# A change to a kernel

A Trainium2 kernel in raw Bass. Each change is traced through the code before it is run; then its result is given, and at the end why.

## The inputs

From the reference program:

~~~python
kernel_name = 'mk_gnn_preln_d1_gnn_r32_28278c'
_drawn_inputs = setup_inputs
def setup_inputs(seed: int=0):
    np.random.seed(seed)
    _w = jnp.asarray
    def _rec_inputs():
        import jax
        import jax.numpy as jnp
        _gk = jax.random.key(seed)
        x = -0.0003929 + 0.9999 * jax.random.normal(jax.random.fold_in(_gk, 1), (1024, 512), jnp.float32)
        _s = jax.random.randint(jax.random.fold_in(_gk, 2), (16384,), 0, 1024, jnp.int32)
        _d = jax.random.randint(jax.random.fold_in(_gk, 3), (16384,), 0, 1024, jnp.int32)
        _loop = jnp.arange(1024, dtype=jnp.int32)
        src = jnp.concatenate([_s, _d, _loop])
        dst = jnp.concatenate([_d, _s, _loop])
        _o = jnp.argsort(dst, stable=True)
        src = src[_o]
        dst = dst[_o]
        edge_weight = jax.random.uniform(jax.random.fold_in(_gk, 13), (33792,), jnp.float32, 0.0, 0.999999)
        return (x, src, dst, edge_weight)
    x, src, dst, edge_weight = _rec_inputs()
    def _L0_gnn_setup():
        import jax, jax.numpy as jnp
        import numpy as np
        N = 1024
        E = 16384
        D = 512
        G = 512
        key = jax.random.key(seed)
        ks = jax.random.split(key, 16)
        inp = {'feat': jax.random.normal(ks[0], (N, D), jnp.float32), 'src': jax.random.randint(ks[1], (E,), 0, N, jnp.int32), 'dst': jax.random.randint(ks[2], (E,), 0, N, jnp.int32), 'adj_vals': jax.random.uniform(ks[3], (E,), jnp.float32), 'graph_ids': jnp.arange(N, dtype=jnp.int32) // (N // G), 'W0': jax.random.normal(ks[4], (D, D), jnp.float32) * 0.05, 'b0': jnp.zeros((D,), jnp.float32), 'W1': jax.random.normal(ks[5], (D, D), jnp.float32) * 0.05, 'b1': jnp.zeros((D,), jnp.float32), 'gW1': jax.random.normal(ks[6], (D, D), jnp.float32) * 0.05, 'gb1': jnp.zeros((D,), jnp.float32), 'gW2': jax.random.normal(ks[7], (D, D), jnp.float32) * 0.05, 'gb2': jnp.zeros((D,), jnp.float32), 'gW3': jax.random.normal(ks[8], (D, D), jnp.float32) * 0.05, 'gb3': jnp.zeros((D,), jnp.float32), 'gWs': jax.random.normal(ks[9], (D, D), jnp.float32) * 0.05, 'gbs': jnp.zeros((D,), jnp.float32)}
        return inp
    _L0_gnn_all = _L0_gnn_setup()
    _L0_gnn_in = {k: v for k, v in _L0_gnn_all.items() if k in ('W0', 'b0', 'W1', 'b1', 'gW1', 'gb1', 'gW2', 'gb2', 'gW3', 'gb3', 'gWs', 'gbs')}
    del _L0_gnn_all
    return {'x': x, 'src': src, 'dst': dst, 'edge_weight': edge_weight, 'L0_gnn_W0': _L0_gnn_in['W0'], 'L0_gnn_b0': _L0_gnn_in['b0'], 'L0_gnn_W1': _L0_gnn_in['W1'], 'L0_gnn_b1': _L0_gnn_in['b1'], 'L0_gnn_gW1': _L0_gnn_in['gW1'], 'L0_gnn_gb1': _L0_gnn_in['gb1'], 'L0_gnn_gW2': _L0_gnn_in['gW2'], 'L0_gnn_gb2': _L0_gnn_in['gb2'], 'L0_gnn_gW3': _L0_gnn_in['gW3'], 'L0_gnn_gb3': _L0_gnn_in['gb3'], 'L0_gnn_gWs': _L0_gnn_in['gWs'], 'L0_gnn_gbs': _L0_gnn_in['gbs']}
def setup_inputs(seed=0):
    import zlib
    import numpy as np
    out = dict(_drawn_inputs(seed))
    spreads = {'L0_gnn_b0': (0.0, 0.288),
     'L0_gnn_b1': (0.0, 0.8),
     'L0_gnn_gb1': (0.0, 0.1),
     'L0_gnn_gb2': (0.0, 0.1),
     'L0_gnn_gb3': (0.0, 0.1),
     'L0_gnn_gbs': (0.0, 0.1)}
    factors = {'edge_weight': 5.952}
    for name, (base, spread) in spreads.items():
        noise = np.random.default_rng([zlib.crc32(name.encode()), seed]).standard_normal(out[name].shape)
        drawn = base * np.exp(spread * noise) if base else spread * noise
        out[name] = jnp.asarray(drawn.astype(out[name].dtype))
    for name, factor in factors.items():
        out[name] = (out[name] * factor).astype(out[name].dtype)
    return out
~~~

## The kernel

This version passes the check below. Parts that the changes do not touch are left out, as marked.

~~~python
import concourse.bass as bass
from concourse import mybir
from contextlib import ExitStack
F32 = mybir.dt.float32
BF16 = mybir.dt.bfloat16
I32 = mybir.dt.int32
U32 = mybir.dt.uint32
ALU = mybir.AluOpType
ACT = mybir.ActivationFunctionType
AX_X = mybir.AxisListType.X
F16 = mybir.dt.float16
F32R = mybir.dt.float32r
P = 128
def gnn_block(nc, x, src, dst, edge_weight, W0, b0, W1, b1, gW1, gb1, gW2, gb2, gW3, gb3, gWs, gbs, out):
    N, D = x.shape
    E = src.shape[0]
    MT = N // P
    FT = D // P
    WIN = 8
    NW = N // WIN
    CH = 3
    CAP = CH * P
    KEYS = WIN * MT
    NG = N // P
    NH = 2 * NG
    HD = P // 2
    HC = HD // WIN * CH
    EP = E // P
    BLK = 24
    NB = EP // BLK
    Q = P // FT
    EPS = 1e-5
    TOP = 2.0 ** 14
    TINY = 2.0 ** -100
    LOW_AFTER = {1: [0], 2: [1], 3: [2], 4: [3], 5: [], 6: [], 7: [4, 5], 8: [], 9: [6, 7], 10: [8], 11: [9],
                 12: [10], 13: [11], 14: [12, 13], 15: [], 16: [14, 15]}
    PE_ORDER = [("product", 0), ("build", 6), ("build", 7), ("product", 1), ("build", 8), ("product", 2),
                ("build", 9), ("product", 3), ("build", 10), ("build", 11), ("product", 4), ("build", 12),
                ("build", 13), ("product", 5), ("build", 14), ("build", 15), ("product", 6), ("product", 7)]
    assert NW == P and KEYS * (HD // WIN) == 512 and EP % BLK == 0 and CAP % BLK == 0 and NG == MT == 8
    ctx = ExitStack()
    with ctx:
        def sb(name, shape, dt=F32):
            return ctx.enter_context(nc.sbuf_tensor(name, shape, dt))
        def ps(name, shape, dt=F32):
            return ctx.enter_context(nc.psum_tensor(name, shape, dt))
        def sem(name):
            return ctx.enter_context(nc.semaphore(name))
# ... lines 49 to 74 left out
        w_unscale = sb("w_unscale", [P, 1])
        S_LO, KEY, W_HI, W_LO = range(4)
        pairs = sb("pairs", [P, 4, NW * CH, 2], F16)
        oh_lo = sb("oh_lo", [P, 2, HC, P], F16)
        oh_key = sb("oh_key", [P, 2, HC, KEYS], F16)
        wkey = sb("wkey", [P, 2, 2, HC, KEYS], F16)
        at_hi = sb("at_hi", [P, 2, MT, P], F32R)
        at_lo = sb("at_lo", [P, 2, MT, P], F32R)
        c_part = sb("c_part", [P, NG, MT])
        c_sum = sb("c_sum", [P, MT])
        c_junk = sb("c_junk", [P, MT, P], F16)
# ... lines 86 to 90 left out
        ntn = sb("ntn", [P, 2, MT])
        negm = sb("negm", [P, MT])
        h0 = sb("h0", [P, 2, D])
        h0t = sb("h0t", [P, 2, D])
        sup_hi = sb("sup_hi", [P, MT, D], F32R)
        sup_lo = sb("sup_lo", [P, MT, D], F32R)
        w_sb = {k: sb(f"w_{k}", [P, FT, D]) for k in ("W0", "W1", "gW1", "gW2", "gW3")}
        b_sb = {k: sb(f"b_{k}", [1, D]) for k in ("b1", "gb1", "gb2", "gb3", "gbs")}
        b0_sb = sb("b0_sb", [2, D])
        b0_r = sb("b0_r", [2, 2, D], F32R)
        b0_t = sb("b0_t", [2, 2, D])
        h1 = sb("h1", [P, MT, D])
        col = sb("col", [P, 4, FT])
        rep = sb("rep", [P, 4, FT, Q])
        words = wkey[:, :, :, :, :].rearrange("p a b c k -> p (a b c k)")
        g_src = words[:, 0:2 * CAP].bitcast(I32)
# ... lines 107 to 122 left out
        w_gWs = w_sb["W0"]
        ps_a = ps("ps_a", [P, 2, 2, 512])
        ps_g = ps("ps_g", [P, 2, 512])
        ps_m = ps("ps_m", [P, 2, 512])
        s_dst, s_wf, s_sf, s_w0, s_b0, s_wts, s_gws = (sem(k) for k in (
            "s_dst", "s_wf", "s_sf", "s_w0", "s_b0", "s_wts", "s_gws"))
        s_x = [sem(f"s_x{k}") for k in range(MT // 2)]
        s_const, s_ident, s_ones, s_b0p, s_b0r = (sem(k) for k in ("s_const", "s_ident", "s_ones", "s_b0p", "s_b0r"))
        s_below, s_diag, s_wrep, s_cnt, s_ok, s_okcnt, s_start = (sem(k) for k in (
            "s_below", "s_diag", "s_wrep", "s_cnt", "s_ok", "s_okcnt", "s_start"))
        s_gsd, s_gw, s_edge, s_etr, s_pairs = (sem(k) for k in ("s_gsd", "s_gw", "s_edge", "s_etr", "s_pairs"))
        s_onehot, s_wk, s_built, s_athi, s_atlo, s_c = (sem(k) for k in (
            "s_onehot", "s_wk", "s_built", "s_athi", "s_atlo", "s_c"))
        s_var, s_std, s_rstd, s_h0, s_h0tp, s_h0t, s_supp, s_suphi, s_suplo = (sem(k) for k in (
            "s_var", "s_std", "s_rstd", "s_h0", "s_h0tp", "s_h0t", "s_supp", "s_suphi", "s_suplo"))
        s_agg, s_h1, s_csum, s_acc = (sem(k) for k in ("s_agg", "s_h1", "s_csum", "s_acc"))
        s_colp, s_col, s_rep, s_rowp, s_rows, s_rowsg, s_finp, s_rowsum, s_row, s_y, s_out = (sem(k) for k in (
            "s_colp", "s_col", "s_rep", "s_rowp", "s_rows", "s_rowsg", "s_finp", "s_rowsum", "s_row", "s_y", "s_out"))
# ... lines 141 to 143 left out
        NCONST = 6
        @block.sync
        def _(sp):
            sp.dma_start(dst_flat[:, :], dst.rearrange("(p e) -> p e", p=P)).then_inc(s_dst, 16)
            sp.dma_start(w_flat[:, :], edge_weight.rearrange("(p e) -> p e", p=P)).then_inc(s_wf, 16)
            xv = x.rearrange("(m p) d -> p m d", p=P)
            for m in range(0, MT, 2):
                sp.dma_start(xn[:, m:m + 2, :], xv[:, m:m + 2, :]).then_inc(s_x[m // 2], 16)
            sp.dma_start(w_sb["W0"][:, :, :], W0.rearrange("(f p) d -> p f d", p=P)).then_inc(s_w0, 16)
            for r in range(2):
                sp.dma_start(b0_sb[r:r + 1, :], b0.rearrange("(a d) -> a d", a=1)).then_inc(s_b0, 16)
            sp.wait_ge(s_gsd, 32)
            sp.wait_ge(s_gw, 16)
            sp.dma_start(src_flat[:, :], src.rearrange("(p e) -> p e", p=P)).then_inc(s_sf, 16)
            for k, v in (("b1", b1), ("gb1", gb1), ("gb2", gb2), ("gb3", gb3), ("gbs", gbs)):
                sp.dma_start(b_sb[k][:, :], v.rearrange("(a d) -> a d", a=1)).then_inc(s_wts, 16)
            for k, v in (("W1", W1), ("gW1", gW1), ("gW2", gW2), ("gW3", gW3)):
                sp.dma_start(w_sb[k][:, :, :], v.rearrange("(f p) d -> p f d", p=P)).then_inc(s_wts, 16)
            sp.wait_ge(s_supp, MT)
            sp.dma_start(w_gWs[:, :, :], gWs.rearrange("(f p) d -> p f d", p=P)).then_inc(s_gws, 16)
            ov = out.rearrange("(m p) d -> p m d", p=P)
            for m in range(MT):
                sp.wait_ge(s_y, m + 1)
                sp.dma_start(ov[:, m, :], xn[:, m, :]).then_inc(s_out, 16)
            sp.wait_ge(s_out, 16 * MT)
        @block.gpsimd
        def _(pool):
            def iota(o, pattern, mult, s):
                pool.iota(o, pattern, base=0, channel_multiplier=mult,
                          allow_small_or_imprecise_dtypes=True).then_inc(s, 1)
            iota(iota_16[:, :], [[1, P]], 0, s_const)
            pool.memset(blk_cols[:, :, 0], 1.0).then_inc(s_const, 1)
            iota(blk_cols[:, :, 1], [[0, NB]], 1, s_const)
            iota(blk_cols[:, :, 2], [[1, NB]], 0, s_const)
            pool.memset(ones_16[:, :], 1.0).then_inc(s_const, 1)
            iota(win_base[:, :], [[0, 1]], WIN, s_const)
            pool.memset(ident[:, :], 0.0).then_inc(s_ident, 1)
            pool.memset(ones_32[:, :], 1.0).then_inc(s_ident, 1)
            pool.memset(ident_16[:, :], 0.0).then_inc(s_ident, 1)
            pool.wait_ge(s_ident, 3)
            for m in (ident, ident_16):
                pool.affine_select(out=m[:, :], in_=m[:, :], compare_op=ALU.not_equal, fill=1.0, base=0,
                                   pattern=[[-1, P]], channel_multiplier=1).then_inc(s_ident, 1)
            pool.memset(node_count[:, :], float(N)).then_inc(s_ones, 1)
            pool.memset(ones_r[:, :].bitcast(F32), 1.0).then_inc(s_ones, 1)
            pool.memset(sel[:, :], 0.0).then_inc(s_ones, 1)
            pool.wait_ge(s_ones, 3)
            for f in range(FT):
                pool.memset(sel[f * Q:f * Q + 1, :], 1.0).then_inc(s_ones, 1)
            iota(row_id[:, 0:1], [[0, 1]], 1, s_b0p)
            pool.wait_ge(s_b0p, 1)
            pool.tensor_scalar(row_id[:, 1:2], row_id[:, 0:1], -1.0, 1.0, ALU.mult, ALU.add).then_inc(s_b0p, 1)
            pool.wait_ge(s_start, 2)
            for g, v, s in ((g_src, src, s_gsd), (g_dst, dst, s_gsd), (g_w, edge_weight, s_gw)):
                pool.indirect_dma_start(g, None, v.rearrange("(e one) -> e one", one=1),
                                        bass.IndirectOffsetOnAxis(ap=start[:, :], axis=0)).then_inc(s, 16)
            pool.wait_ge(s_b0, 32)
            pool.wait_ge(s_b0r, 1)
            pool.tensor_tensor(b0_t[:, 0, :], b0_sb[:, :], b0_r[:, 0, :].bitcast(F32), ALU.subtract).then_inc(s_b0p, 1)
            pool.wait_ge(s_b0p, 3)
            pool.tensor_scalar(b0_t[:, 0, :], b0_t[:, 0, :], row_id[:, 0:1], None, ALU.mult).then_inc(s_b0p, 1)
            pool.tensor_scalar(b0_t[:, 1, :], b0_r[:, 0, :].bitcast(F32), row_id[:, 1:2], None,
                               ALU.mult).then_inc(s_b0p, 1)
            pool.wait_ge(s_b0p, 5)
            pool.tensor_tensor(b0_r[:, 1, :], b0_t[:, 0, :], b0_t[:, 1, :], ALU.add).then_inc(s_b0r, 1)
            iota(iota_key[:, :], [[1, 512]], 0, s_b0p)
        @block.vector
        def _(dve):
            v = nc.vector
            chain = [0]
            def mark(ins):
                chain[0] += 1
                ins.then_inc(s_v, 1)
            def link(ins):
                mark(ins)
                dve.wait_ge(s_v, chain[0])
            def in_pairs(ap):
                return ap.rearrange("p (k two) -> p k two", two=2).unsqueeze(1)
            dve.wait_ge(s_dst, 16)
            blocks = dst_flat[:, :].rearrange("p (b e) -> p b e", e=BLK)
            mark(v.tensor_reduce(blk[:, 0, 0, :], blocks, AX_X, ALU.max))
# ... lines 225 to 251 left out
            def statistics(k):
                t = slice(k * MT // 2, (k + 1) * MT // 2)
                for m in range(k * MT // 2, (k + 1) * MT // 2):
                    if m % 2 == 0:
                        dve.wait_ge(s_x[m // 2], 16)
                    mark(v.bn_stats(stats[:, m, :], xn[:, m, :]))
                dve.wait_ge(s_v, chain[0])
                for m in range(k * MT // 2, (k + 1) * MT // 2):
                    mark(v.bn_aggr(mv[:, m, :], stats[:, m, :]))
                dve.wait_ge(s_v, chain[0])
                v.tensor_scalar(ntn[:, 0, t], mv[:, t, 1], EPS, None, ALU.add).then_inc(s_var, 1)
            def inverse_root(k):
                t = slice(k * MT // 2, (k + 1) * MT // 2)
                dve.wait_ge(s_std, k + 1)
                link(v.reciprocal(rstd[:, t], std[:, t]))
                link(v.tensor_tensor(ntn[:, 1, t], rstd[:, t], rstd[:, t], ALU.mult))
                link(v.tensor_tensor(ntn[:, 1, t], ntn[:, 1, t], ntn[:, 0, t], ALU.mult))
                link(v.tensor_scalar(ntn[:, 1, t], ntn[:, 1, t], -0.5, 1.5, ALU.mult, ALU.add))
                link(v.tensor_tensor(rstd[:, t], rstd[:, t], ntn[:, 1, t], ALU.mult))
                v.scalar_tensor_tensor(negm[:, t], mv[:, t, 0], -1.0, rstd[:, t], ALU.mult, ALU.mult).then_inc(s_rstd, 1)
# ... lines 272 to 293 left out
            def onehots(h, b, reused):
                cols = pairs[:, :, bass.ds(h * HC, HC), :]
                if reused:
                    dve.wait_ge(s_built, h - 1)
                v.tensor_tensor(oh_lo[:, b].rearrange("p c (k two) -> p c k two", two=2),
                                in_pairs(iota_16[:, :]).broadcast_to([P, HC, P // 2, 2]),
                                cols[:, S_LO].unsqueeze(2).broadcast_to([P, HC, P // 2, 2]),
                                ALU.is_equal).then_inc(s_onehot, 1)
                v.tensor_tensor(oh_key[:, b].rearrange("p c (k two) -> p c k two", two=2),
                                in_pairs(iota_16[:, 0:KEYS]).broadcast_to([P, HC, KEYS // 2, 2]),
                                cols[:, KEY].unsqueeze(2).broadcast_to([P, HC, KEYS // 2, 2]),
                                ALU.is_equal).then_inc(s_onehot, 1)
            def weighted(h, b):
                cols = pairs[:, :, bass.ds(h * HC, HC), :]
                dve.wait_ge(s_onehot, 2 * h + 2)
                for part in range(2):
                    v.tensor_tensor(wkey[:, b, part].rearrange("p c (k two) -> p c k two", two=2),
                                    oh_key[:, b].rearrange("p c (k two) -> p c k two", two=2),
                                    cols[:, W_HI + part].unsqueeze(2).broadcast_to([P, HC, KEYS // 2, 2]),
                                    ALU.mult).then_inc(s_wk, 1)
            def factors(h, b, reused=True):
                onehots(h, b, reused)
                weighted(h, b)
            def sup_low(m):
                dve.wait_ge(s_suphi, m + 1)
                v.tensor_tensor(sup_lo[:, m, :], ps_g[:, m % 2, :], sup_hi[:, m, :].bitcast(F32),
                                ALU.subtract).then_inc(s_suplo, 1)
            def at_low(h, par, b):
                dve.wait_ge(s_athi, h + 1)
                d = slice(b * HD, (b + 1) * HD)
                v.scalar_tensor_tensor(at_lo[:, par, :, d].rearrange("p s d -> p d s"),
                                       ps_a[:, par, b, :].rearrange("p (d s) -> p d s", s=MT), w_unscale[:, :],
                                       at_hi[:, par, :, d].bitcast(F32).rearrange("p s d -> p d s"),
                                       ALU.mult, ALU.subtract).then_inc(s_atlo, 1)
            def general_factors(h):
                with dve.Fori(0, EP) as e:
                    step = h * EP + e
                    dve.wait_ge(s_gen_mm, step + 1)
                    v.tensor_scalar(gen_oh, iota_16[:, :], gen_lo[:, bass.ds(e, 1)], None,
                                    ALU.is_equal).then_inc(s_gen_f, 1)
                    dve.wait_ge(s_gen_key, h + 1)
                    v.tensor_scalar(gen_rhs, iota_key[:, :], gen_key[:, bass.ds(e, 1)], w_flat[:, bass.ds(e, 1)],
                                    ALU.is_equal, ALU.mult).then_inc(s_gen_f, 1)
                dve.wait_ge(s_gen_f, 2 * (h + 1) * EP)
                v.tensor_scalar(gen_key, gen_key, -512.0, None, ALU.add).then_inc(s_gen_key, 1)
            dve.wait_ge(s_start, 2)
            order_reg = dve.value_load(flag[0:1, 0:1], min_val=0, max_val=1)
            before_branch = chain[0]
            with dve.If(order_reg == 1):
                sup_low(0)
                dve.wait_ge(s_pairs, 2)
                onehots(0, 0, False)
                inverse_root(1)
                sup_low(1)
                dve.wait_ge(s_pairs, 4)
                weighted(0, 0)
                for h in range(1, NH):
                    onehots(h, h % 2, h >= 2)
                    if h + 1 < MT:
                        sup_low(h + 1)
                    weighted(h, h % 2)
                    for done in LOW_AFTER[h]:
                        at_low(done, done // 2 % 2, done % 2)
                for done in LOW_AFTER[NH]:
                    at_low(done, done // 2 % 2, done % 2)
            with dve.Else():
                chain[0] = before_branch
                inverse_root(1)
                dve.wait_ge(s_sf, 16)
                dve.wait_ge(s_b0p, 6)
                v.tensor_scalar(gen_int[:, 0, :], src_flat[:, :], P - 1, None, ALU.bitwise_and).then_inc(s_gen_v, 1)
# ... lines 365 to 368 left out
                v.scalar_tensor_tensor(gen_key, dst_flat[:, :], float(MT), gen_int[:, 1, :],
                                       ALU.mult, ALU.add).then_inc(s_gen_key, 1)
                v.tensor_scalar(w_flat[:, :], w_flat[:, :], w_scale[:, :], None, ALU.mult).then_inc(s_gen_v, 1)
                dve.wait_ge(s_gen_v, 4)
                for m in range(MT):
                    sup_low(m)
                with dve.Fori(0, NG // 2) as p:
                    for par in range(2):
                        for b in range(2):
                            general_factors(4 * p + 2 * par + b)
                        for b in range(2):
                            at_low(4 * p + 2 * par + b, par, b)
            dve.wait_ge(s_c, NG * MT)
            v.tensor_reduce(chk[:, 0:MT], c_part[:, :, :].rearrange("p g s -> p s g"), AX_X, ALU.add).then_inc(s_csum, 1)
            dve.wait_ge(s_csum, 1)
            v.tensor_scalar(c_sum[:, :], chk[:, 0:MT], w_unscale[:, :], None, ALU.mult).then_inc(s_csum, 1)
            dve.wait_ge(s_csum, 2)
            dve.wait_ge(s_built, NH)
            for i in range(MT):
                dve.wait_ge(s_h1, i + 1)
                if i == 0:
                    v.tensor_scalar(acc, h1[:, 0, :], c_sum[:, 0:1], None, ALU.mult).then_inc(s_acc, 1)
                else:
                    dve.wait_ge(s_acc, i)
                    v.scalar_tensor_tensor(acc, h1[:, i, :], c_sum[:, i:i + 1], acc, ALU.mult,
                                           ALU.add).then_inc(s_acc, 1)
            def repeat(k):
                v.tensor_copy(rep[:, k], col[:, k, :].unsqueeze(2).broadcast_to([P, FT, Q])).then_inc(s_rep, 1)
            dve.wait_ge(s_colp, 1)
            v.tensor_copy(rep[:, 0], ps_m[:, 0, 0:FT].unsqueeze(2).broadcast_to([P, FT, Q])).then_inc(s_rep, 1)
            dve.wait_ge(s_col, 1)
            repeat(1)
# ... lines 401 to 411 left out
        def _(act):
            a = nc.scalar
            def root(k):
                t = slice(k * MT // 2, (k + 1) * MT // 2)
                act.wait_ge(s_var, k + 1)
                a.activation(std[:, t], ntn[:, 0, t], ACT.Sqrt).then_inc(s_std, 1)
            def normalise(m):
                act.wait_ge(s_rstd, m // (MT // 2) + 1)
                if m >= 2:
                    act.wait_ge(s_h0tp, m - 1)
                a.activation(h0[:, m % 2, :], xn[:, m, :], ACT.Relu, bias=negm[:, m:m + 1],
                             scale=rstd[:, m:m + 1]).then_inc(s_h0, 1)
            def h0t_out(m):
                act.wait_ge(s_h0tp, m + 1)
                if m >= 2:
                    act.wait_ge(s_supp, m - 1)
                a.activation(h0t[:, m % 2, :], ps_m[:, m % 2, :], ACT.Copy).then_inc(s_h0t, 1)
            def sup_high(m):
                act.wait_ge(s_supp, m + 1)
                a.activation(sup_hi[:, m, :], ps_g[:, m % 2, :], ACT.Copy).then_inc(s_suphi, 1)
            def edge_values(r):
                act.wait_ge(s_etr, r + 2 - r % 2)
                half = ps_a[:, 0, r // 2, :].bitcast(F16)[:, r % 2 * CAP:r % 2 * CAP + CAP]
                a.activation(pairs[:, r].rearrange("p (w c) two -> p w c two", c=CH),
                             half.rearrange("p (c w) -> p w c", c=CH).unsqueeze(3).broadcast_to([P, NW, CH, 2]),
                             ACT.Copy).then_inc(s_pairs, 1)
            def at_high(h, par, b, i, reused=True):
                act.wait_ge(s_built, h + 1)
                if reused and b == 0:
                    act.wait_ge(s_agg, i - 1)
                a.activation(at_hi[:, par, :, b * HD:(b + 1) * HD].rearrange("p s d -> p d s"),
                             ps_a[:, par, b, :].rearrange("p (d s) -> p d s", s=MT), ACT.Copy,
                             scale=w_unscale[:, :]).then_inc(s_athi, 1)
            def column_sums(i, par, first=False):
                act.wait_ge(s_atlo, 2 * i + 2)
                if not first:
                    act.wait_ge(s_c, MT * i)
                for s in range(MT):
                    a.activation(c_junk[:, s, :], ps_a[:, par].rearrange("p b (d s) -> p (b d) s", s=MT)[:, :, s],
                                 ACT.Copy, accum_out=c_part[:, bass.ds(i, 1), s]).then_inc(s_c, 1)
            def h1_out(i, par):
                act.wait_ge(s_agg, i + 1)
                a.activation(h1[:, bass.ds(i, 1), :], ps_g[:, par:par + 1, :], ACT.Relu).then_inc(s_h1, 1)
            root(0)
            act.wait_ge(s_start, 2)
            order_reg = act.value_load(flag[0:1, 0:1], min_val=0, max_val=1)
            act.wait_ge(s_wrep, 2)
            normalise(0)
            normalise(1)
            h0t_out(0)
            normalise(2)
            h0t_out(1)
            normalise(3)
            act.wait_ge(s_b0, 32)
            a.activation(b0_r[:, 0, :], b0_sb[:, :], ACT.Copy).then_inc(s_b0r, 1)
            sup_high(0)
            h0t_out(2)
            with act.If(order_reg == 1):
                for r in range(4):
                    edge_values(r)
                root(1)
                for m in range(2, MT + 1):
                    if m + 2 < MT:
                        normalise(m + 2)
                    sup_high(m - 1)
# ... lines 477 to 489 left out
                        h1_out(i - 2, par)
                        column_sums(i, par)
            with act.Else():
                root(1)
                for m in range(2, MT + 1):
                    if m + 2 < MT:
                        normalise(m + 2)
                    sup_high(m - 1)
# ... lines 498 to 527 left out
        def _(pe):
            mm = nc.tensor.matmul
            pe.wait_ge(s_const, NCONST)
            for a in range(2):
                pe.wait_ge(s_below, a + 1)
                for b in range(NB):
                    last = mm(ps_m[:, 0, 3 * a:3 * a + 3], below[:, a, b, :], blk_cols[:, b, :], start=b == 0,
                              stop=b == NB - 1)
            last.then_inc(s_cnt, 1)
            pe.wait_ge(s_diag, 1)
            mm(ps_g[:, 0, 0:P], ones_32[:, :], w_diag[:, :], start=True, stop=True).then_inc(s_wrep, 1)
            pe.wait_ge(s_ok, 1)
            mm(ps_m[:, 1, 0:1], ones_16[:, :], in_order[:, :], start=True, stop=True).then_inc(s_okcnt, 1)
            def transpose_h0(m):
                pe.wait_ge(s_h0, m + 1)
                if m >= 2:
                    pe.wait_ge(s_h0t, m - 1)
                for f in range(FT):
                    last = nc.tensor.transpose(ps_m[:, m % 2, f * P:(f + 1) * P], h0[:, m % 2, f * P:(f + 1) * P],
                                               ident[:, :])
                last.then_inc(s_h0tp, 1)
            def support(m):
                if m == 0:
                    pe.wait_ge(s_w0, 16)
                pe.wait_ge(s_h0t, m + 1)
                if m >= 2:
                    pe.wait_ge(s_suplo, m - 1)
                for f in range(FT):
                    last = mm(ps_g[:, m % 2, :], h0t[:, m % 2, f * P:(f + 1) * P], w_sb["W0"][:, f, :],
                              start=f == 0, stop=f == FT - 1)
                last.then_inc(s_supp, 1)
            def transpose_edges(r):
                pe.wait_ge(s_edge, r + 1)
                half = ps_a[:, 0, r // 2, :].bitcast(F16)
                for c in range(CH):
                    o = r % 2 * CAP + c * P
                    last = nc.tensor.transpose(half[:, o:o + P], edge4[:, r, c * P:(c + 1) * P], ident_16[:, :])
                last.then_inc(s_etr, 1)
            def build(h):
                b, par = h % 2, h // 2 % 2
# ... lines 568 to 578 left out
            def aggregate(i, par, reused=True):
                pe.wait_ge(s_atlo, 2 * i + 2)
                if reused:
                    pe.wait_ge(s_h1, i - 1)
                o = ps_g[:, par, :]
                mm(o, ones_r[:, :], b0_r[:, 1, :], start=True, stop=False)
                for s in range(MT):
                    mm(o, at_hi[:, par, s, :], sup_hi[:, s, :], start=False, stop=False)
                    mm(o, at_hi[:, par, s, :], sup_lo[:, s, :], start=False, stop=False)
                    last = mm(o, at_lo[:, par, s, :], sup_hi[:, s, :], start=False, stop=s == MT - 1)
                last.then_inc(s_agg, 1)
            def general_build(h, par, b, i, reused):
                if reused:
                    pe.wait_ge(s_c, MT * (i - 1))
                pe.wait_ge(s_gen_f, 2 * h * EP + 2)
                mm(ps_a[:, par, b, :], gen_oh, gen_rhs, start=True, stop=False,
                   skip_group_check=True).then_inc(s_gen_mm, 1)
                with pe.Fori(1, EP) as e:
                    pe.wait_ge(s_gen_f, 2 * h * EP + 2 * e + 2)
                    mm(ps_a[:, par, b, :], gen_oh, gen_rhs, start=False, stop=True,
                       skip_group_check=True).then_inc(s_gen_mm, 1)
                pe.wait_ge(s_gen_mm, (h + 1) * EP + 1)
                pe.sem_inc(s_built, 1)
# ... lines 602 to 604 left out
            pe.wait_ge(s_wrep, 2)
            transpose_h0(0)
            transpose_h0(1)
            support(0)
            transpose_h0(2)
            with pe.If(order_reg == 1):
                for r in range(4):
                    transpose_edges(r)
                support(1)
                for m in range(2, MT):
                    if m + 1 < MT:
                        transpose_h0(m + 1)
# ... lines 617 to 619 left out
                    build(m - 2)
                pe.wait_ge(s_ones, 3 + FT)
                pe.wait_ge(s_b0r, 2)
                pe.wait_ge(s_suplo, MT)
                for step, i in PE_ORDER:
                    if step == "build":
                        build(i)
                    else:
                        aggregate(i, i % 2, i >= 2)
            with pe.Else():
                support(1)
                for m in range(2, MT):
                    if m + 1 < MT:
                        transpose_h0(m + 1)
                    support(m)
                pe.wait_ge(s_ones, 3 + FT)
                pe.wait_ge(s_b0r, 2)
                pe.wait_ge(s_suplo, MT)
                pe.sem_inc(s_gen_mm, 1)
                for i in range(2):
# ... lines 640 to 650 left out
            def row_layer(o, k, wt):
                pe.wait_ge(s_rep, k + 1)
                for f in range(FT):
                    last = mm(o[f * Q:(f + 1) * Q, :], rep[:, k, f, :], wt[:, f, :], start=True, stop=True)
                last.then_inc(s_rowp, 1)
            def to_column(o, n):
                pe.wait_ge(s_rows, n)
                for q in range(FT):
                    last = mm(o[:, q:q + 1], rows[:, q * P:(q + 1) * P], sel[:, 0:1], start=False, stop=True,
                              skip_group_check=True)
                last.then_inc(s_colp, 1)
            def to_row(o, ready, n, sums, part):
                pe.wait_ge(ready, n)
                mm(o, sums[:, :], part, start=False, stop=True).then_inc(s_finp, 1)
            pe.wait_ge(s_wts, 16 * 9)
            pe.wait_ge(s_c, MT * NG)
            mm(ps_a[:, 0, 0, :], ones_32[0:1, :], b_sb["gbs"][:, :], start=True, stop=False)
            mm(ps_a[:, 1, 0, :], ones_32[0:1, :], b_sb["gb3"][:, :], start=True, stop=False)
            for k, (bias, unit) in enumerate(((b_sb["b1"], node_count[:, :]), (b_sb["gb1"], one), (b_sb["gb2"], one))):
                for q in range(FT):
                    mm(cols_p[:, k * FT + q:k * FT + q + 1], bias[:, q * P:(q + 1) * P], unit,
                       start=k == 0 and q == 0, stop=False, skip_group_check=True)
            pe.wait_ge(s_h1, NG)
            pe.wait_ge(s_acc, MT)
            for q in range(FT):
                last = mm(ps_m[:, 0, q:q + 1], acc[:, q * P:(q + 1) * P], ones_32[:, 0:1], start=True, stop=True)
            last.then_inc(s_colp, 1)
            row_layer(ps_g[:, 1, :], 0, w_sb["W1"])
            to_column(cols_p[:, 0:FT], 1)
            row_layer(ps_g[:, 0, :], 1, w_sb["gW1"])
            pe.wait_ge(s_gws, 16)
            row_layer(ps_a[:, 0, 1, :], 1, w_gWs)
            to_column(cols_p[:, FT:2 * FT], 2)
            row_layer(ps_g[:, 1, :], 2, w_sb["gW2"])
            to_row(ps_a[:, 0, 0, :], s_rowsg, 1, sel, rows_g)
            to_column(cols_p[:, 2 * FT:3 * FT], 3)
            row_layer(ps_g[:, 0, :], 3, w_sb["gW3"])
            to_row(ps_a[:, 1, 0, :], s_rows, 4, sel, rows)
_INS = ['x', 'src', 'dst', 'edge_weight', 'L0_gnn_W0', 'L0_gnn_b0', 'L0_gnn_W1', 'L0_gnn_b1', 'L0_gnn_gW1',
        'L0_gnn_gb1', 'L0_gnn_gW2', 'L0_gnn_gb2', 'L0_gnn_gW3', 'L0_gnn_gb3', 'L0_gnn_gWs', 'L0_gnn_gbs']
_OUTS = [((1024, 512), 'float32')]
def kernel(**inputs):
# ... lines 693 to 698 left out
    for name in _INS:
        a = _np.ascontiguousarray(inputs[name])
        arrays[f"in_{name}_dram"] = a
        args.append(nc.dram_tensor(f"in_{name}_dram", a.shape, _mybir.dt.from_np(a.dtype), kind="ExternalInput").ap())
    for i, (shape, dtype) in enumerate(_OUTS):
        dt = _mybir.dt.from_np(_np.dtype(dtype))
        args.append(nc.dram_tensor(f"out_{i}_dram", shape, dt, kind="ExternalOutput").ap())
# ... lines 706 to 709 left out
~~~

## The check

Each version is built for the chip and then run in the instruction-level simulator with its race detector on. The run must end, and the outputs must be finite and agree with the reference within bounds. A version can fail by a data race, a semaphore race, a deadlock, NaN or inf, wrong values, a read of memory that it has not written, or a refusal by the build. The simulator fills memory that was never written with NaN and refuses most reads of bytes that still belong to an earlier tile. The race detector takes semaphore waits and drains, with what follows from them, as order. Queue order serves between TensorE's matmuls and transposes, except in the row-tile case below; on another engine it does not order a compute instruction's write after an earlier compute instruction's read, whatever the distance. It also counts as data races, when nothing orders them, two engines on one PSUM bank and 32-partition quadrant, reads included; two matmuls from different row tiles of one tiling mode into one bank and quadrant; and two Pool instructions in which different Q7 cores both read or both write the same 16 partitions, the cores being counted from each operand's start partition. A wait on an engine's compute instruction covers its earlier compute instructions. Most reads of SBUF or PSUM bytes last written under another tensor's name are refused, padding included.

## Change 1, to the kernel above

~~~diff
--- before.py
+++ after.py
@@ -32,8 +32,6 @@
     EPS = 1e-5
     TOP = 2.0 ** 14
     TINY = 2.0 ** -100
-    LOW_AFTER = {1: [0], 2: [1], 3: [2], 4: [3], 5: [], 6: [], 7: [4, 5], 8: [], 9: [6, 7], 10: [8], 11: [9],
-                 12: [10], 13: [11], 14: [12, 13], 15: [], 16: [14, 15]}
     PE_ORDER = [("product", 0), ("build", 6), ("build", 7), ("product", 1), ("build", 8), ("product", 2),
                 ("build", 9), ("product", 3), ("build", 10), ("build", 11), ("product", 4), ("build", 12),
                 ("build", 13), ("product", 5), ("build", 14), ("build", 15), ("product", 6), ("product", 7)]
@@ -79,6 +77,7 @@
         oh_key = sb("oh_key", [P, 2, HC, KEYS], F16)
         wkey = sb("wkey", [P, 2, 2, HC, KEYS], F16)
         at_hi = sb("at_hi", [P, 2, MT, P], F32R)
+        at_all = sb("at_all", [P, 2, MT, HD])
         at_lo = sb("at_lo", [P, 2, MT, P], F32R)
         c_part = sb("c_part", [P, NG, MT])
         c_sum = sb("c_sum", [P, MT])
@@ -91,15 +90,20 @@
         ntn = sb("ntn", [P, 2, MT])
         negm = sb("negm", [P, MT])
         h0 = sb("h0", [P, 2, D])
-        h0t = sb("h0t", [P, 2, D])
+        h0t_hi = sb("h0t_hi", [P, 2, D], F32R)
         sup_hi = sb("sup_hi", [P, MT, D], F32R)
         sup_lo = sb("sup_lo", [P, MT, D], F32R)
-        w_sb = {k: sb(f"w_{k}", [P, FT, D]) for k in ("W0", "W1", "gW1", "gW2", "gW3")}
+        w_sb = {k: sb(f"w_{k}", [P, FT, D]) for k in ("W0", "W1", "gW1", "gW2")}
         b_sb = {k: sb(f"b_{k}", [1, D]) for k in ("b1", "gb1", "gb2", "gb3", "gbs")}
         b0_sb = sb("b0_sb", [2, D])
         b0_r = sb("b0_r", [2, 2, D], F32R)
         b0_t = sb("b0_t", [2, 2, D])
+        with ExitStack() as early:
+            w0_hi = early.enter_context(nc.sbuf_tensor("w0_hi", [P, FT, D], F32R))
+            w0_lo = early.enter_context(nc.sbuf_tensor("w0_lo", [P, FT, D], F32R))
+            h0t_lo = early.enter_context(nc.sbuf_tensor("h0t_lo", [P, 2, D], F32R))
         h1 = sb("h1", [P, MT, D])
+        w_sb["gW3"] = sb("w_gW3", [P, FT, D])
         col = sb("col", [P, 4, FT])
         rep = sb("rep", [P, 4, FT, Q])
         words = wkey[:, :, :, :, :].rearrange("p a b c k -> p (a b c k)")
@@ -124,8 +128,8 @@
         ps_a = ps("ps_a", [P, 2, 2, 512])
         ps_g = ps("ps_g", [P, 2, 512])
         ps_m = ps("ps_m", [P, 2, 512])
-        s_dst, s_wf, s_sf, s_w0, s_b0, s_wts, s_gws = (sem(k) for k in (
-            "s_dst", "s_wf", "s_sf", "s_w0", "s_b0", "s_wts", "s_gws"))
+        s_dst, s_wf, s_sf, s_w0, s_b0, s_wts, s_gws, s_gw3 = (sem(k) for k in (
+            "s_dst", "s_wf", "s_sf", "s_w0", "s_b0", "s_wts", "s_gws", "s_gw3"))
         s_x = [sem(f"s_x{k}") for k in range(MT // 2)]
         s_const, s_ident, s_ones, s_b0p, s_b0r = (sem(k) for k in ("s_const", "s_ident", "s_ones", "s_b0p", "s_b0r"))
         s_below, s_diag, s_wrep, s_cnt, s_ok, s_okcnt, s_start = (sem(k) for k in (
@@ -133,8 +137,9 @@
         s_gsd, s_gw, s_edge, s_etr, s_pairs = (sem(k) for k in ("s_gsd", "s_gw", "s_edge", "s_etr", "s_pairs"))
         s_onehot, s_wk, s_built, s_athi, s_atlo, s_c = (sem(k) for k in (
             "s_onehot", "s_wk", "s_built", "s_athi", "s_atlo", "s_c"))
-        s_var, s_std, s_rstd, s_h0, s_h0tp, s_h0t, s_supp, s_suphi, s_suplo = (sem(k) for k in (
-            "s_var", "s_std", "s_rstd", "s_h0", "s_h0tp", "s_h0t", "s_supp", "s_suphi", "s_suplo"))
+        s_w0hi, s_w0lo, s_var, s_std, s_rstd, s_h0, s_h0tp, s_h0thi, s_h0tlo, s_supp, s_suphi, s_suplo = (sem(k) for k in (
+            "s_w0hi", "s_w0lo", "s_var", "s_std", "s_rstd", "s_h0", "s_h0tp", "s_h0thi", "s_h0tlo", "s_supp", "s_suphi",
+            "s_suplo"))
         s_agg, s_h1, s_csum, s_acc = (sem(k) for k in ("s_agg", "s_h1", "s_csum", "s_acc"))
         s_colp, s_col, s_rep, s_rowp, s_rows, s_rowsg, s_finp, s_rowsum, s_row, s_y, s_out = (sem(k) for k in (
             "s_colp", "s_col", "s_rep", "s_rowp", "s_rows", "s_rowsg", "s_finp", "s_rowsum", "s_row", "s_y", "s_out"))
@@ -157,10 +162,12 @@
             sp.dma_start(src_flat[:, :], src.rearrange("(p e) -> p e", p=P)).then_inc(s_sf, 16)
             for k, v in (("b1", b1), ("gb1", gb1), ("gb2", gb2), ("gb3", gb3), ("gbs", gbs)):
                 sp.dma_start(b_sb[k][:, :], v.rearrange("(a d) -> a d", a=1)).then_inc(s_wts, 16)
-            for k, v in (("W1", W1), ("gW1", gW1), ("gW2", gW2), ("gW3", gW3)):
+            for k, v in (("W1", W1), ("gW1", gW1), ("gW2", gW2)):
                 sp.dma_start(w_sb[k][:, :, :], v.rearrange("(f p) d -> p f d", p=P)).then_inc(s_wts, 16)
+            sp.wait_ge(s_w0lo, FT)
+            sp.dma_start(w_gWs[:, :, :], gWs.rearrange("(f p) d -> p f d", p=P)).then_inc(s_gws, 16)
             sp.wait_ge(s_supp, MT)
-            sp.dma_start(w_gWs[:, :, :], gWs.rearrange("(f p) d -> p f d", p=P)).then_inc(s_gws, 16)
+            sp.dma_start(w_sb["gW3"][:, :, :], gW3.rearrange("(f p) d -> p f d", p=P)).then_inc(s_gw3, 16)
             ov = out.rearrange("(m p) d -> p m d", p=P)
             for m in range(MT):
                 sp.wait_ge(s_y, m + 1)
@@ -197,6 +204,10 @@
             for g, v, s in ((g_src, src, s_gsd), (g_dst, dst, s_gsd), (g_w, edge_weight, s_gw)):
                 pool.indirect_dma_start(g, None, v.rearrange("(e one) -> e one", one=1),
                                         bass.IndirectOffsetOnAxis(ap=start[:, :], axis=0)).then_inc(s, 16)
+            for f in range(FT):
+                pool.wait_ge(s_w0hi, f + 1)
+                pool.tensor_tensor(w0_lo[:, f, :], w_sb["W0"][:, f, :], w0_hi[:, f, :].bitcast(F32),
+                                   ALU.subtract).then_inc(s_w0lo, 1)
             pool.wait_ge(s_b0, 32)
             pool.wait_ge(s_b0r, 1)
             pool.tensor_tensor(b0_t[:, 0, :], b0_sb[:, :], b0_r[:, 0, :].bitcast(F32), ALU.subtract).then_inc(s_b0p, 1)
@@ -207,6 +218,14 @@
             pool.wait_ge(s_b0p, 5)
             pool.tensor_tensor(b0_r[:, 1, :], b0_t[:, 0, :], b0_t[:, 1, :], ALU.add).then_inc(s_b0r, 1)
             iota(iota_key[:, :], [[1, 512]], 0, s_b0p)
+            with pool.Fori(0, NG // 2) as p:
+                for par in range(2):
+                    for b in range(2):
+                        h = 4 * p + 2 * par + b
+                        pool.wait_ge(s_athi, 2 * h + 2)
+                        d = slice(b * HD, (b + 1) * HD)
+                        pool.tensor_tensor(at_lo[:, par, :, d], at_all[:, b, :, :],
+                                           at_hi[:, par, :, d].bitcast(F32), ALU.subtract).then_inc(s_atlo, 1)
         @block.vector
         def _(dve):
             v = nc.vector
@@ -318,13 +337,12 @@
                 dve.wait_ge(s_suphi, m + 1)
                 v.tensor_tensor(sup_lo[:, m, :], ps_g[:, m % 2, :], sup_hi[:, m, :].bitcast(F32),
                                 ALU.subtract).then_inc(s_suplo, 1)
-            def at_low(h, par, b):
-                dve.wait_ge(s_athi, h + 1)
-                d = slice(b * HD, (b + 1) * HD)
-                v.scalar_tensor_tensor(at_lo[:, par, :, d].rearrange("p s d -> p d s"),
-                                       ps_a[:, par, b, :].rearrange("p (d s) -> p d s", s=MT), w_unscale[:, :],
-                                       at_hi[:, par, :, d].bitcast(F32).rearrange("p s d -> p d s"),
-                                       ALU.mult, ALU.subtract).then_inc(s_atlo, 1)
+            def h0t_low(m):
+                dve.wait_ge(s_h0thi, m + 1)
+                if m >= 2:
+                    dve.wait_ge(s_supp, m - 1)
+                v.tensor_tensor(h0t_lo[:, m % 2, :], ps_m[:, m % 2, :], h0t_hi[:, m % 2, :].bitcast(F32),
+                                ALU.subtract).then_inc(s_h0tlo, 1)
             def general_factors(h):
                 with dve.Fori(0, EP) as e:
                     step = h * EP + e
@@ -338,24 +356,26 @@
                 v.tensor_scalar(gen_key, gen_key, -512.0, None, ALU.add).then_inc(s_gen_key, 1)
             dve.wait_ge(s_start, 2)
             order_reg = dve.value_load(flag[0:1, 0:1], min_val=0, max_val=1)
+            h0t_low(0)
+            h0t_low(1)
             before_branch = chain[0]
             with dve.If(order_reg == 1):
-                sup_low(0)
                 dve.wait_ge(s_pairs, 2)
                 onehots(0, 0, False)
                 inverse_root(1)
-                sup_low(1)
+                sup_low(0)
+                h0t_low(2)
                 dve.wait_ge(s_pairs, 4)
                 weighted(0, 0)
+                sup_low(1)
+                h0t_low(3)
                 for h in range(1, NH):
                     onehots(h, h % 2, h >= 2)
                     if h + 1 < MT:
                         sup_low(h + 1)
+                    if h + 3 < MT:
+                        h0t_low(h + 3)
                     weighted(h, h % 2)
-                    for done in LOW_AFTER[h]:
-                        at_low(done, done // 2 % 2, done % 2)
-                for done in LOW_AFTER[NH]:
-                    at_low(done, done // 2 % 2, done % 2)
             with dve.Else():
                 chain[0] = before_branch
                 inverse_root(1)
@@ -371,13 +391,13 @@
                 v.tensor_scalar(w_flat[:, :], w_flat[:, :], w_scale[:, :], None, ALU.mult).then_inc(s_gen_v, 1)
                 dve.wait_ge(s_gen_v, 4)
                 for m in range(MT):
+                    if m >= 2:
+                        h0t_low(m)
                     sup_low(m)
                 with dve.Fori(0, NG // 2) as p:
                     for par in range(2):
                         for b in range(2):
                             general_factors(4 * p + 2 * par + b)
-                        for b in range(2):
-                            at_low(4 * p + 2 * par + b, par, b)
             dve.wait_ge(s_c, NG * MT)
             v.tensor_reduce(chk[:, 0:MT], c_part[:, :, :].rearrange("p g s -> p s g"), AX_X, ALU.add).then_inc(s_csum, 1)
             dve.wait_ge(s_csum, 1)
@@ -425,7 +445,7 @@
                 act.wait_ge(s_h0tp, m + 1)
                 if m >= 2:
                     act.wait_ge(s_supp, m - 1)
-                a.activation(h0t[:, m % 2, :], ps_m[:, m % 2, :], ACT.Copy).then_inc(s_h0t, 1)
+                a.activation(h0t_hi[:, m % 2, :], ps_m[:, m % 2, :], ACT.Copy).then_inc(s_h0thi, 1)
             def sup_high(m):
                 act.wait_ge(s_supp, m + 1)
                 a.activation(sup_hi[:, m, :], ps_g[:, m % 2, :], ACT.Copy).then_inc(s_suphi, 1)
@@ -442,8 +462,12 @@
                 a.activation(at_hi[:, par, :, b * HD:(b + 1) * HD].rearrange("p s d -> p d s"),
                              ps_a[:, par, b, :].rearrange("p (d s) -> p d s", s=MT), ACT.Copy,
                              scale=w_unscale[:, :]).then_inc(s_athi, 1)
+                if reused or h >= 2:
+                    act.wait_ge(s_atlo, h - 1)
+                a.activation(at_all[:, b, :, :].rearrange("p s d -> p d s"),
+                             ps_a[:, par, b, :].rearrange("p (d s) -> p d s", s=MT), ACT.Copy,
+                             scale=w_unscale[:, :]).then_inc(s_athi, 1)
             def column_sums(i, par, first=False):
-                act.wait_ge(s_atlo, 2 * i + 2)
                 if not first:
                     act.wait_ge(s_c, MT * i)
                 for s in range(MT):
@@ -452,24 +476,27 @@
             def h1_out(i, par):
                 act.wait_ge(s_agg, i + 1)
                 a.activation(h1[:, bass.ds(i, 1), :], ps_g[:, par:par + 1, :], ACT.Relu).then_inc(s_h1, 1)
+            act.wait_ge(s_b0, 32)
+            a.activation(b0_r[:, 0, :], b0_sb[:, :], ACT.Copy).then_inc(s_b0r, 1)
             root(0)
+            act.wait_ge(s_w0, 16)
+            for f in range(FT):
+                a.activation(w0_hi[:, f, :], w_sb["W0"][:, f, :], ACT.Copy).then_inc(s_w0hi, 1)
             act.wait_ge(s_start, 2)
             order_reg = act.value_load(flag[0:1, 0:1], min_val=0, max_val=1)
             act.wait_ge(s_wrep, 2)
             normalise(0)
             normalise(1)
             h0t_out(0)
-            normalise(2)
             h0t_out(1)
-            normalise(3)
-            act.wait_ge(s_b0, 32)
-            a.activation(b0_r[:, 0, :], b0_sb[:, :], ACT.Copy).then_inc(s_b0r, 1)
-            sup_high(0)
-            h0t_out(2)
             with act.If(order_reg == 1):
                 for r in range(4):
                     edge_values(r)
+                normalise(2)
+                normalise(3)
                 root(1)
+                sup_high(0)
+                h0t_out(2)
                 for m in range(2, MT + 1):
                     if m + 2 < MT:
                         normalise(m + 2)
@@ -490,7 +517,11 @@
                         h1_out(i - 2, par)
                         column_sums(i, par)
             with act.Else():
+                normalise(2)
+                normalise(3)
                 root(1)
+                sup_high(0)
+                h0t_out(2)
                 for m in range(2, MT + 1):
                     if m + 2 < MT:
                         normalise(m + 2)
@@ -541,21 +572,28 @@
             def transpose_h0(m):
                 pe.wait_ge(s_h0, m + 1)
                 if m >= 2:
-                    pe.wait_ge(s_h0t, m - 1)
+                    pe.wait_ge(s_h0tlo, m - 1)
                 for f in range(FT):
                     last = nc.tensor.transpose(ps_m[:, m % 2, f * P:(f + 1) * P], h0[:, m % 2, f * P:(f + 1) * P],
                                                ident[:, :])
                 last.then_inc(s_h0tp, 1)
             def support(m):
+                def products(h0t, w0, first=False, final=False):
+                    for f in range(FT):
+                        last = mm(ps_g[:, m % 2, :], h0t[:, m % 2, f * P:(f + 1) * P], w0[:, f, :],
+                                  start=first and f == 0, stop=final and f == FT - 1)
+                    return last
+                pe.wait_ge(s_h0thi, m + 1)
                 if m == 0:
-                    pe.wait_ge(s_w0, 16)
-                pe.wait_ge(s_h0t, m + 1)
+                    pe.wait_ge(s_w0hi, FT)
                 if m >= 2:
                     pe.wait_ge(s_suplo, m - 1)
-                for f in range(FT):
-                    last = mm(ps_g[:, m % 2, :], h0t[:, m % 2, f * P:(f + 1) * P], w_sb["W0"][:, f, :],
-                              start=f == 0, stop=f == FT - 1)
-                last.then_inc(s_supp, 1)
+                products(h0t_hi, w0_hi, first=True)
+                pe.wait_ge(s_h0tlo, m + 1)
+                products(h0t_lo, w0_hi)
+                if m == 0:
+                    pe.wait_ge(s_w0lo, FT)
+                products(h0t_hi, w0_lo, final=True).then_inc(s_supp, 1)
             def transpose_edges(r):
                 pe.wait_ge(s_edge, r + 1)
                 half = ps_a[:, 0, r // 2, :].bitcast(F16)
@@ -605,11 +643,11 @@
             pe.wait_ge(s_wrep, 2)
             transpose_h0(0)
             transpose_h0(1)
-            support(0)
-            transpose_h0(2)
             with pe.If(order_reg == 1):
                 for r in range(4):
                     transpose_edges(r)
+                support(0)
+                transpose_h0(2)
                 support(1)
                 for m in range(2, MT):
                     if m + 1 < MT:
@@ -627,6 +665,8 @@
                     else:
                         aggregate(i, i % 2, i >= 2)
             with pe.Else():
+                support(0)
+                transpose_h0(2)
                 support(1)
                 for m in range(2, MT):
                     if m + 1 < MT:
@@ -662,7 +702,7 @@
             def to_row(o, ready, n, sums, part):
                 pe.wait_ge(ready, n)
                 mm(o, sums[:, :], part, start=False, stop=True).then_inc(s_finp, 1)
-            pe.wait_ge(s_wts, 16 * 9)
+            pe.wait_ge(s_wts, 16 * 8)
             pe.wait_ge(s_c, MT * NG)
             mm(ps_a[:, 0, 0, :], ones_32[0:1, :], b_sb["gbs"][:, :], start=True, stop=False)
             mm(ps_a[:, 1, 0, :], ones_32[0:1, :], b_sb["gb3"][:, :], start=True, stop=False)
@@ -684,6 +724,7 @@
             row_layer(ps_g[:, 1, :], 2, w_sb["gW2"])
             to_row(ps_a[:, 0, 0, :], s_rowsg, 1, sel, rows_g)
             to_column(cols_p[:, 2 * FT:3 * FT], 3)
+            pe.wait_ge(s_gw3, 16)
             row_layer(ps_g[:, 0, :], 3, w_sb["gW3"])
             to_row(ps_a[:, 1, 0, :], s_rows, 4, sel, rows)
 _INS = ['x', 'src', 'dst', 'edge_weight', 'L0_gnn_W0', 'L0_gnn_b0', 'L0_gnn_W1', 'L0_gnn_b1', 'L0_gnn_gW1',
~~~

### Trace

1. Diff inventory.
 - `LOW_AFTER` goes, and `at_all` [128,2,8,64] F32 arrives (4 KiB).
 - `h0t` becomes `h0t_hi` F32R. `w0_hi`, `w0_lo`, `h0t_lo` live in an inner `ExitStack` that closes before `h1` and the moved `w_gW3`.
 - Semaphores: `s_gw3`, `s_w0hi`, `s_w0lo`, `s_h0thi`, `s_h0tlo` added; `s_h0t` removed.
 - SP: `gWs` load waits `s_w0lo`, `gW3` load waits `s_supp`.
 - Pool: computes `w0_lo` and, in a loop, `at_lo`.
 - DVE: `at_low` removed, `h0t_low` added.
 - Act: `at_high` issues two copies, `column_sums` loses its `s_atlo` wait, `w0_hi` is added, the b0 copy, `normalise`, `sup_high`, `h0t_out` move.
 - PE: `support` is three product groups; order changes; `s_wts` count is 8, and a `s_gw3` wait is added.

2. Names and counts. The widened tuple has twelve targets and twelve strings. `s_wts` now receives five biases and W1, gW1, gW2, eight loads, matching `16 * 8`. `gW3` has its own 16 and `row_layer(..., 3, w_sb["gW3"])` follows `pe.wait_ge(s_gw3, 16)`.

3. Do the overlaid bytes collide? `w0_hi` and `w0_lo` are 8 KiB each, `h0t_lo` 4 KiB; `h1` is 16 KiB and `w_gW3` 8 KiB. With stack-like reuse, `h1` covers the two weights and `w_gW3` covers `h0t_lo` plus 4 KiB. `h1_out` writes after `s_agg`; `aggregate` comes after `pe.wait_ge(s_suplo, MT)` and all `support` calls, so every PE read of the weights has finished (matmuls complete in program order, as the Trainium skill's TensorE page says). Pool's read of `w0_hi` precedes `s_w0lo`, which PE awaited. `gW3` waits `s_supp` ≥ 8, which covers the last read of `h0t_lo`; the DVE writes precede it through `s_h0tlo`. Readers of `h1` wait `s_h1`, those of `w_gW3` wait `s_gw3`, so each reads bytes written under its own name.

4. Space. Net growth is `at_all`, 4 KiB, with the three new early tensors hidden under `h1` and `w_gW3`. Hidden allocations prevent forming the total.

5. `W0` reuse. `gWs` overwrites W0 after `s_w0lo` ≥ 4. Act read W0 before each `s_w0hi`, Pool after it; PE no longer reads W0. The load is ordered after both readers.

6. `w0` split. Act waits `s_w0` 16, copies four slices; Pool waits `f + 1` and subtracts. Pool operands are SBUF only, shapes [128,512]. `support(0)` waits `s_w0hi` 4 and `s_w0lo` 4 before use. All three groups multiply F32R by F32R, so hi·hi + lo·hi + hi·lo loses only the lo·lo term. `start` is true only for f=0 of the first group, `stop` only at the last of the third.

7. `h0t` buffers and `ps_m` banks. Trip m=0: Act reads bank 0 and increments `s_h0thi`; DVE waits 1, reads the same bank, increments `s_h0tlo`; `transpose_h0(2)` waits `s_h0tlo` 1. No two engines overlap on the bank. For m=2, `h0t_out` waits `s_supp` 1; `support(0)` had itself waited `s_h0tlo` 1, so both the PE and DVE reads of `h0t_hi[0]` are over. `h0t_low(2)` waits `s_supp` 1 for `h0t_lo`. For m=7, the count is 6, i.e. supports 0..5, including 5, which shares the slot. At the end, `support(7)` waits `s_h0tlo` 8, so later PE writes to `ps_m` follow the last DVE read.

8. Does the ordered path hang? PE: transposes 0 and 1, edges, support 0, transpose 2, support 1. Act: h0t_out 0 and 1, edge values, normalise 2 and 3 (`s_h0tp` 1, 2), root(1), sup_high(0), h0t_out(2). DVE: h0t_low 0 and 1, wait pairs 2, onehots, inverse_root(1) (needs root(1), which precedes sup_high(0)), sup_low(0), h0t_low(2), weighted(0), sup_low(1), h0t_low(3). `h0t_low(3)` needs transpose 3, which needs `s_h0tlo` 2 and `s_h0` 4: available. For general h, `h0t_low(h+3)` stands before `weighted(h)` and needs `transpose_h0(h+3)`, at PE trip m=h+2, after `build(h-1)`. That build needs `weighted(h-1)`, already issued. `transpose_h0(h+3)` itself needs `s_h0tlo` h+2, satisfied by h0t_low(h+1). With h=4 (last), transpose 7 is at m=6 after build(3): available. No cycle appears; part of the PE and Act loops is hidden.

9. Fallback path: DVE does `sup_low(0)`, `sup_low(1)`, `h0t_low(2)`, `sup_low(2)`. `support(2)` needs `s_suplo` 1 and `s_h0tlo` 3; `transpose_h0(3)` needs `s_h0tlo` 2. `s_b0p` 6 comes from `iota_key`, before Pool's new loop. This advances.

10. `at_all` and `at_lo`. Each `at_high` adds two to `s_athi`; Pool waits `2 * h + 2`: 2 for h=0, 32 for h=15. Slot b of `at_all` was last read at h-2, and `wait_ge(s_atlo, h - 1)` is exactly h-1 finished Pool instructions. For h=2 that is 1. For static unreused h of 0 or 1 the wait is skipped; for a loop register `reused` short-circuits. Pool reads [128,8,64] operands, all SBUF, and every Pool instruction starts at partition 0, so cores keep their own partitions.

11. Was `at_low`'s own order lost? `at_hi[par]` is rewritten after `s_agg` i-1; aggregate i-2 waited `s_atlo` 2(i-2)+2, so Pool has read it. `at_lo[par]` is rewritten by Pool after `s_athi`, hence after that `s_agg` wait. Aggregate i waits `s_atlo` 2i+2, at most 16, and Pool issues 16. Act's wait on Pool depends on Pool, which depends only on earlier Act copies: no loop.

12. Removed wait in `column_sums`. It kept Act off a bank DVE was reading; DVE no longer reads `ps_a` there. `s_built` was awaited in `at_high`. Completion of `s_c` covers earlier Act reads, so `general_build`'s `s_c` guard still protects the banks. The ordered `build` guard is hidden and not guessed at.

13. Moved b0 copy. Act waits `s_b0` 32 from ungated SP loads; Pool's `s_b0r` 1 is met sooner. Pool's preceding `s_w0hi` waits depend on Act code before `s_start`, behind only `root(0)`, which also stood ahead of Act's `s_start` wait earlier.

14. Weighing. No printed line gives a fault. The riskiest access is the overlay of `h1` on the split weights, closed by `act.wait_ge(s_agg, i + 1)` behind all supports; next is `at_all`, closed by `act.wait_ge(s_atlo, h - 1)`. Residual doubt lies in space and hidden aliases. The forecast is a pass.

Verdict before the run: it passes the check (chance of passing: 79 in 100).

### Result

The version passed the check.

## Why change 1 passed

A near version failed with a data race:

~~~text
RaceCondition: Single-core race (core 0)
WRITE(at_all) without proper synchronization with prior op READ(at_all) which is Pool instruction #38, but this WRITE is only synchronized with Pool instructions through #32.
Prior Instruction I-161 :  PL TensorTensor wait:S[s_athi]>=R[Pool_tmp_158] out=[dt.float32r@at_lo_set:[[2048, 128], [128, 8], [1, 64]]] in=[dt.float32@at_all_set:[[1024, 128], [1, 512]], dt.float32@at_hi_set:[[2048, 128], [128, 8], [1, 64]]] op=AluOpType.subtract  update:S[s_atlo]++1
[cut]
~~~

From that version to this one:

~~~diff
--- before.py
+++ after.py
@@ -463,5 +463,5 @@
                              ps_a[:, par, b, :].rearrange("p (d s) -> p d s", s=MT), ACT.Copy,
                              scale=w_unscale[:, :]).then_inc(s_athi, 1)
-                if reused:
+                if reused or h >= 2:
                     act.wait_ge(s_atlo, h - 1)
                 a.activation(at_all[:, b, :, :].rearrange("p s d -> p d s"),
~~~

The new buffer `at_all` has two slots. Act writes slot `b` for half-window h, and Pool reads it for `at_lo`, so the copy for h must follow Pool's read for h-2. Pool increments `s_atlo` once per half-window in order, so `act.wait_ge(s_atlo, h - 1)` is met exactly when the reads through h-2 are done.

The near version guarded that wait with `if reused:` alone. `reused` describes the parity-indexed buffers, whose slots are first reused at h=4, while `at_all` is indexed by `b` alone and reused from h=2. The likely unguarded copies are therefore h=2 and h=3, the second window of the first pair; their call lines are left out.

The message reports a write to `at_all` against a Pool read (instruction #38, an `at_lo` subtract reading `at_all`), with Act synchronised only through Pool #32. The printed part of it does not name the writing copy. The line `if reused or h >= 2:` adds the wait.

The deciding rule comes from the message and the code: a write needs a semaphore wait covering the other engine's earlier read. The Trainium skill says likewise that engines synchronise only through semaphores.

On a chip. No chip run of this version is shown, and a pass in the simulator leaves that open.

The trace in hindsight. Step 10 decided it: `wait_ge(s_atlo, h - 1)` at h=2 means that the `at_lo` read for h=0 is finished. The near version likely raced on that pair or on h=3 against h=1; the printed part of the message does not say which.

Three steps overstate. Step 13 says the `s_w0hi` waits stand "behind only `root(0)`"; Act's `act.wait_ge(s_b0, 32)`, the b0 copy and `act.wait_ge(s_w0, 16)` also precede, harmless because those SP loads are ungated. Step 11 says Pool "depends only on earlier Act copies"; its loop also sits behind `s_start`, `s_b0` and other waits. Step 10 says "every Pool instruction starts at partition 0"; that holds for the new subtracts, but the memsets of `sel[f * Q:f * Q + 1, :]` start at partitions 0, 32, 64 and 96. The change does not touch them; they stand behind `pool.wait_ge(s_ones, 3)`, and between them and the new subtracts stands `pool.wait_ge(s_b0p, 1)`, on the `row_id` iota that Pool issues after them.

Step 10's claim about which calls skip the wait rests on left-out `at_high` calls, and step 8 on partly left-out loops. The pass settles, for the simulator and on the paths that this run took, the doubts over space and hidden aliases.

To carry over. When a new staging buffer is added beside an existing one, derive its own reuse distance from its index and check that the wait's condition starts at that distance, not at the older buffer's.
